# LSTM step rebuilt: gates laid along the free dimension, VectorE block transpose in place of the PE one, cell update as one fused multiply-reduce

A Trainium2 kernel in raw Bass, reviewed for correctness before it was run.

## The reference

~~~python
import numpy as np
import jax
import jax.numpy as jnp
def _softmax(x, axis=-1):
    return jax.nn.softmax(x, axis=axis)
def _gelu(x):
    return jax.nn.gelu(x, approximate=True)
def _silu(x):
    return jax.nn.silu(x)
def _sigmoid(x):
    return jax.nn.sigmoid(x)
def _layernorm(x, axis=-1, eps=1e-05):
    m = jnp.mean(x, axis=axis, keepdims=True)
    v = jnp.var(x, axis=axis, keepdims=True)
    return (x - m) / jnp.sqrt(v + eps)
def _scatter_add(tgt, idx, src, axis=0):
    return tgt.at[idx].add(src)
def _segment_sum(src, seg, n):
    return jax.ops.segment_sum(src, seg, n)
kernel_name = 'mk_cond_resid_d2_seqx_r4_0dcb30'
def setup_inputs(seed: int=0):
    np.random.seed(seed)
    _w = jnp.asarray
    def _rec_inputs():
        import jax
        import jax.numpy as jnp
        _rk = jax.random.key(seed)
        x = -0.000125 + 0.9999 * jax.random.normal(jax.random.fold_in(_rk, 1), (2, 1024, 256), jnp.float32)
        _lenS = 1024 - jax.random.randint(jax.random.fold_in(_rk, 7), (2,), 0, max(1, 1024 // 4) + 1, jnp.int32)
        _lenS2 = 1024 - jax.random.randint(jax.random.fold_in(_rk, 8), (2,), 0, max(1, 1024 // 4) + 1, jnp.int32)
        cond_1024 = -0.00493535 + 1.00056 * jax.random.normal(jax.random.fold_in(_rk, 11), (2, 256), jnp.float32)
        return (x, cond_1024)
    x, cond_1024 = _rec_inputs()
    def _L0_cond_setup():
        import jax, jax.numpy as jnp
        import numpy as np
        N, T, D, H = (64, 128, 256, 256)
        def lstm_scan(x, h0, Wx, Wh, b):
            xW = jnp.einsum('ntd,dg->ntg', x, Wx) + b
            Hdim = h0.shape[1]
            c0 = jnp.zeros_like(h0)
            def step(carry, xw_t):
                prev_h, prev_c = carry
                a = xw_t + prev_h @ Wh
                i = jax.nn.sigmoid(a[:, :Hdim])
                f = jax.nn.sigmoid(a[:, Hdim:2 * Hdim])
                o = jax.nn.sigmoid(a[:, 2 * Hdim:3 * Hdim])
                g = jnp.tanh(a[:, 3 * Hdim:])
                next_c = f * prev_c + i * g
                next_h = o * jnp.tanh(next_c)
                return ((next_h, next_c), next_h)
            _, hs = jax.lax.scan(step, (h0, c0), jnp.swapaxes(xW, 0, 1))
            return jnp.swapaxes(hs, 0, 1)
        key = jax.random.key(seed)
        k1, k2, k3, k4 = jax.random.split(key, 4)
        x = jax.random.normal(k1, (N, T, D), dtype=jnp.float32)
        h0 = jax.random.normal(k2, (N, H), dtype=jnp.float32)
        Wx = jax.random.normal(k3, (D, 4 * H), dtype=jnp.float32) / np.sqrt(D)
        Wh = jax.random.normal(k4, (H, 4 * H), dtype=jnp.float32) / np.sqrt(H)
        b = jnp.zeros((4 * H,), dtype=jnp.float32)
        return {'x': x, 'h0': h0, 'Wx': Wx, 'Wh': Wh, 'b': b}
    _L0_cond_all = _L0_cond_setup()
    _L0_cond_in = {k: v for k, v in _L0_cond_all.items() if k in ('Wx', 'Wh', 'b')}
    del _L0_cond_all
    def _L1_cond_setup():
        import jax, jax.numpy as jnp
        import numpy as np
        IN_FEATURES = 256
        OUT_FEATURES = 256
        BATCH = 32
        SEQ = 256
        EPS = 1e-08
        key = jax.random.key(seed)
        k1, k2, k3 = jax.random.split(key, 3)
        Efou = jax.random.normal(k1, (BATCH, SEQ, IN_FEATURES), dtype=jnp.float32)
        y = jax.random.normal(k2, (BATCH, IN_FEATURES), dtype=jnp.float32)
        weight = jax.random.normal(k3, (IN_FEATURES, OUT_FEATURES), dtype=jnp.float32)
        return {'Efou': Efou, 'y': y, 'weight': weight}
    _L1_cond_all = _L1_cond_setup()
    _L1_cond_in = {k: v for k, v in _L1_cond_all.items() if k in ('weight',)}
    del _L1_cond_all
    return {'x': x, 'cond_1024': cond_1024, 'L0_cond_Wx': _L0_cond_in['Wx'], 'L0_cond_Wh': _L0_cond_in['Wh'], 'L0_cond_b': _L0_cond_in['b'], 'L1_cond_weight': _L1_cond_in['weight']}
def reference(x, cond_1024, L0_cond_Wx, L0_cond_Wh, L0_cond_b, L1_cond_weight):
    import jax
    import jax.numpy as jnp
    def _L0_cond_ref(x, h0, Wx, Wh, b):
        import jax, jax.numpy as jnp
        import numpy as np
        N, T, D, H = (64, 128, 256, 256)
        def lstm_scan(x, h0, Wx, Wh, b):
            xW = jnp.einsum('ntd,dg->ntg', x, Wx) + b
            Hdim = h0.shape[1]
            c0 = jnp.zeros_like(h0)
            def step(carry, xw_t):
                prev_h, prev_c = carry
                a = xw_t + prev_h @ Wh
                i = jax.nn.sigmoid(a[:, :Hdim])
                f = jax.nn.sigmoid(a[:, Hdim:2 * Hdim])
                o = jax.nn.sigmoid(a[:, 2 * Hdim:3 * Hdim])
                g = jnp.tanh(a[:, 3 * Hdim:])
                next_c = f * prev_c + i * g
                next_h = o * jnp.tanh(next_c)
                return ((next_h, next_c), next_h)
            _, hs = jax.lax.scan(step, (h0, c0), jnp.swapaxes(xW, 0, 1))
            return jnp.swapaxes(hs, 0, 1)
        return lstm_scan(x, h0, Wx, Wh, b)
    def _L1_cond_ref(Efou, y, weight):
        import jax, jax.numpy as jnp
        import numpy as np
        IN_FEATURES = 256
        OUT_FEATURES = 256
        BATCH = 32
        SEQ = 256
        EPS = 1e-08
        scale = 1.0 / np.sqrt(np.float32(weight.shape[0]))
        ys = y * scale
        d = jax.lax.rsqrt(jnp.einsum('bi,io->bo', ys * ys, weight * weight) + EPS)
        out = jnp.einsum('bsi,io->bso', Efou * ys[:, None, :], weight) * d[:, None, :]
        return out
    x = x + _L0_cond_ref(x, cond_1024, L0_cond_Wx, L0_cond_Wh, L0_cond_b)
    x = x + _L1_cond_ref(x, cond_1024, L1_cond_weight)
    return x
_drawn_inputs = setup_inputs
def setup_inputs(seed=0):
    import zlib
    import numpy as np
    out = dict(_drawn_inputs(seed))
    spreads = {'L0_cond_b': (0.0, 0.1)}
    factors = {}
    for name, (base, spread) in spreads.items():
        noise = np.random.default_rng([zlib.crc32(name.encode()), seed]).standard_normal(out[name].shape)
        drawn = base * np.exp(spread * noise) if base else spread * noise
        out[name] = jnp.asarray(drawn.astype(out[name].dtype))
    for name, factor in factors.items():
        out[name] = (out[name] * factor).astype(out[name].dtype)
    return out
~~~

## The kernel before

This version passed the check below.

~~~python
import concourse.bass as bass
from concourse import mybir
from contextlib import ExitStack
P = 128
EPS = 1e-8
F32 = mybir.dt.float32
ACT = mybir.ActivationFunctionType
ALU = mybir.AluOpType
def build(nc, x, cond, Wx, Wh, b, w, out):
    B, SEQ, D = x.shape
    K = D // P
    G = 4
    Q = P // G
    T = 8
    ROWS = T * B
    SETS = 2
    NB = 8
    BODY = NB * T
    R = BODY
    NBODY = SEQ // BODY
    I_, F_, O_, G_ = range(G)
    NU, NF = 3 * B, 2 * B
    NT = NU + NF + B
    SEL = ([(3 * bb + 1, G_, bb) for bb in range(B)] + [(3 * bb + 2, I_, bb) for bb in range(B)]
           + [(NU + 2 * bb + 1, F_, bb) for bb in range(B)] + [(NU + NF + bb, O_, bb) for bb in range(B)])
    C0 = 3
    CELL_COLS = 16
    SCAN1_OUT = slice(C0, C0 + 2 * NU - 1, 2)
    SCAN2_IN = slice(C0 + 1, C0 + 1 + 3 * NF - 2, 3)
    CELL_IN = slice(C0 + 1, C0 + 1 + 6 * B - 5, 6)
    XSTEP = 1
    YSTEPS = list(range(2, 8))
    YDONE = YSTEPS[-1] + 1
    PRODUCTS = 2
    HEAD = 64
    PIECE = 64
    PIECES = P // PIECE
    HC = 2 * K
    ctx = ExitStack()
    with ctx:
        def sb(name, shape):
            return ctx.enter_context(nc.sbuf_tensor(name, shape, F32))
        def sem(name):
            return ctx.enter_context(nc.semaphore(name))
        wx_sb = sb("wx_sb", [P, K, G * D])
        wh_sb = sb("wh_sb", [P, K, G * D])
        bias_sb = sb("bias_sb", [P, G * D])
        ones = sb("ones", [P, Q])
        ident = sb("ident", [P, P])
        sel = sb("sel", [P, T, NT])
        xin = sb("xin", [P, D])
        xT = sb("xT", [P, K, SEQ + R, B])
        xblk = sb("xblk", [P, SETS, K, T, B])
        hst = sb("hst", [P, SETS, K, T * (Q + B)])
        xh = sb("xh", [P, K, B, R])
        gates = sb("gates", [P, K, P])
        scan1_add = sb("scan1_add", [P, NU])
        cell = sb("cell", [P, K, CELL_COLS])
        warmed = sb("warmed", [P, 1])
        tanhc = sb("tanhc", [P, K, B])
        condT = sb("condT", [P, K, B])
        ysq = sb("ysq", [P, K, B])
        yscale = sb("yscale", [P, K, B])
        w_sb = sb("w_sb", [P, K, D])
        wsq = sb("wsq", [P, K, D])
        demod = sb("demod", [P, B, D])
        wmod = sb("wmod", [P, B, K, D])
        ores = sb("ores", [P, NBODY + 1, D])
        pA = [[ctx.enter_context(nc.psum_tensor(f"pA{s}{j}", [P, 512], F32)) for j in range(K)] for s in range(SETS)]
        pT = [ctx.enter_context(nc.psum_tensor(f"pT{j}", [P, 512], F32)) for j in range(K)]
        pX = [ctx.enter_context(nc.psum_tensor(f"pX{s}", [P, 512], F32)) for s in range(2)]
        x_loaded, cond_loaded, w_loaded, wx_loaded, wh_loaded, bias_loaded, out_written = (sem(n) for n in (
            "x_loaded", "cond_loaded", "w_loaded", "wx_loaded", "wh_loaded", "bias_loaded", "out_written"))
        buffers_zeroed, ident_zeroed, ident_ready, operands_ready = (sem(n) for n in (
            "buffers_zeroed", "ident_zeroed", "ident_ready", "operands_ready"))
        ys_ready, squares_ready, demod_summed, demod_added, demod_rooted, demod_ready, wmod_ready = (sem(n) for n in (
            "ys_ready", "squares_ready", "demod_summed", "demod_added", "demod_rooted", "demod_ready", "wmod_ready"))
        x_transposed, xT_ready, xblk_ready, block_filled = (sem(n) for n in (
            "x_transposed", "xT_ready", "xblk_ready", "block_filled"))
        xh_ready, result_summed, result_ready = (sem(n) for n in ("xh_ready", "result_summed", "result_ready"))
        sums_ready = [sem(f"sums_ready{j}") for j in range(K)]
        sigmoids_ready = [sem(f"sigmoids_ready{j}") for j in range(K)]
        gates_transposed = [sem(f"gates_transposed{j}") for j in range(K)]
        u_ready = [sem(f"u_ready{j}") for j in range(K)]
        cell_ready = [sem(f"cell_ready{j}") for j in range(K)]
        cells_kept = sem("cells_kept")
        tanh_ready = [sem(f"tanh_ready{j}") for j in range(K)]
        h_ready = [sem(f"h_ready{j}") for j in range(K)]
        block = ctx.enter_context(nc.Block())
        def chunk(q, j):
            return slice(q * D + j * P, q * D + (j + 1) * P)
        def hcols(ls, j):
            blk, t = divmod(ls, T)
            return hst[:, blk % SETS, j, (Q + B) * t:(Q + B) * t + B]
        @block.sync
        def _(sp):
            def load(body):
                for bb in range(B):
                    sp.dma_start(xin[bb * R:(bb + 1) * R, :], x[bb, bass.ds(body * R, R), :]).then_inc(x_loaded, 16)
            def store(body):
                for bb in range(B):
                    sp.dma_start(out[bb, bass.ds(body * R, R), :],
                                 ores[bb * R:(bb + 1) * R, bass.ds(body + 1, 1), :].rearrange("p o d -> p (o d)")
                                 ).then_inc(out_written, 16)
            load(0)
            sp.dma_start(w_sb[:, :, :], w.rearrange("(k p) o -> p k o", p=P)).then_inc(w_loaded, 16)
            sp.dma_start(wx_sb[:, :, :], Wx.rearrange("(k p) g -> p k g", p=P)).then_inc(wx_loaded, 16)
            for body in (1, 2):
                sp.wait_ge(x_transposed, K * body)
                load(body)
            with sp.Fori(1, NBODY - 2) as it:
                sp.wait_ge(x_transposed, it * K + 2 * K)
                load(it + 2)
                sp.wait_ge(result_ready, it + 1)
                store(it - 1)
            sp.wait_ge(x_transposed, NBODY * K)
            load(NBODY - 1)
            for body in range(NBODY - 3, NBODY):
                sp.wait_ge(result_ready, body + 2)
                store(body)
            sp.wait_ge(out_written, 16 * B * NBODY)
        @block.gpsimd
        def _(pool):
            pool.memset(ident[:, :], 0.0).then_inc(ident_zeroed, 1)
            pool.wait_ge(ident_zeroed, 1)
            pool.affine_select(out=ident[:, :], in_=ident[:, :], compare_op=ALU.not_equal, fill=1.0,
                               base=0, pattern=[[-1, P]], channel_multiplier=1).then_inc(ident_ready, 1)
            for n in range(HC):
                pool.memset(xh[:, n // 2, :, n % 2 * (R // 2):(n % 2 + 1) * (R // 2)], 0.0).then_inc(xh_ready, 1)
            pool.wait_ge(xT_ready, K)
            pool.tensor_copy(xblk[:, 0, :, :, :], xT[:, :, 0:T, :]).then_inc(xblk_ready, 1)
            with pool.Fori(0, NBODY) as it:
                for n in range(NB):
                    st = n % SETS
                    blk = it * NB + n
                    pool.wait_ge(block_filled, blk + 1)
                    pool.wait_ge(xh_ready, blk * HC + HC)
                    if n == NB - 1:
                        pool.wait_ge(xT_ready, it * K + 2 * K)
                    pool.tensor_copy(xblk[:, 1 - st, :, :, :],
                                     xT[:, :, bass.ds((it * NB + (n + 1)) * T, T), :]).then_inc(xblk_ready, 1)
                    for j in range(K):
                        pool.wait_ge(h_ready[j], (it * NB + (n + 1)) * T + 1)
                    if n == 0:
                        pool.wait_ge(result_summed, it + 1)
                    for j in range(K):
                        diag = [hst[:, m, j, :].rearrange("p (t c) -> p t c", c=Q + B)[:, :, 0:B] for m in range(SETS)]
                        xhj = xh[:, j, :, n * T:(n + 1) * T].rearrange("p b t -> p t b")
                        pool.tensor_tensor(xhj[:, 0:T - 1, :], xblk[:, st, j, 0:T - 1, :],
                                           diag[st][:, 1:T, :], ALU.add).then_inc(xh_ready, 1)
                        pool.tensor_tensor(xhj[:, T - 1:T, :], xblk[:, st, j, T - 1:T, :],
                                           diag[1 - st][:, 0:1, :], ALU.add).then_inc(xh_ready, 1)
        @block.scalar
        def _(act):
            for bb in range(B):
                act.dma_start(condT[:, :, bb], cond[bb, :].rearrange("(k p) -> p k", p=P),
                              allow_slow_non_contiguous=True).then_inc(cond_loaded, 16)
            act.wait_ge(buffers_zeroed, 1)
            act.dma_start(bias_sb[0:1, :], b.rearrange("(a n) -> a n", a=1)).then_inc(bias_loaded, 16)
            act.dma_start(wh_sb[:, :, :], Wh.rearrange("(k p) g -> p k g", p=P)).then_inc(wh_loaded, 16)
            act.wait_ge(demod_added, 1)
            act.activation(demod[:, :, :], demod[:, :, :], ACT.Sqrt).then_inc(demod_rooted, 1)
            act.activation(warmed[:, :], ones[:, 0:1], ACT.Sigmoid)
            def result(slot):
                act.wait_ge(result_summed, slot + 1)
                act.activation(ores[:, bass.ds(slot, 1), :].rearrange("p o d -> p (o d)"), pX[0][:, 0:D],
                               ACT.Copy).then_inc(result_ready, 1)
            with act.Fori(0, NBODY) as it:
                i = it * BODY
                for ls in range(BODY):
                    st, t = divmod(ls, T)
                    st %= SETS
                    for j in range(K):
                        act.wait_ge(sums_ready[j], i + (ls + 1))
                        for lo in range(0, P, PIECE):
                            act.activation(gates[:, j, lo:lo + PIECE], pA[st][j][:, lo:lo + PIECE],
                                           ACT.Sigmoid).then_inc(sigmoids_ready[j], 1)
                    for j in range(K):
                        act.wait_ge(cell_ready[j], i + (ls + 1))
                        act.activation(tanhc[:, j, :], pT[j][:, NT + 1:NT + NF:2], ACT.Tanh,
                                       scale=2.0).then_inc(tanh_ready[j], 1)
                    if ls == YDONE:
                        result(it)
            result(NBODY)
        @block.tensor
        def _(pe):
            def transposes(k):
                pe.transpose(pX[1][:, k * P:(k + 1) * P], xin[:, k * P:(k + 1) * P], ident[:, :]).then_inc(x_transposed, 1)
            pe.wait_ge(ident_ready, 1)
            pe.wait_ge(x_loaded, 16 * B)
            for k in range(K):
                transposes(k)
            pe.wait_ge(squares_ready, 1)
            for bb in range(B):
                for k in range(K):
                    last = pe.matmul(pX[0][:, bb * D:(bb + 1) * D], ysq[:, k, bb:bb + 1].broadcast_to([P, P]), wsq[:, k, :],
                                     start=(k == 0), stop=(k == K - 1))
            last.then_inc(demod_summed, 1)
            def filler(bank):
                pe.matmul(pX[bank][0:Q, 3 * P:4 * P], ones[:, :], wh_sb[:, 0, 0:P], start=True, stop=True)
            def fill(st, j, part):
                for q in range(G):
                    if part == 0:
                        last = pe.matmul(pA[st][j][q * Q:(q + 1) * Q, 0:P], ones[:, :], bias_sb[:, chunk(q, j)],
                                         start=True, stop=False, skip_group_check=True)
                    else:
                        last = pe.matmul(pA[st][j][q * Q:q * Q + ROWS, 0:P], xblk[:, st, part - 1, :, :],
                                         wx_sb[:, part - 1, chunk(q, j)], start=False, stop=False, skip_group_check=True)
                return last
            FILLS = [(j, part) for j in range(K) for part in range(1 + K)]
            def rec(st, t, j, k, lo=0, hi=P):
                M = B * (t + 1)
                for q in range(G):
                    last = pe.matmul(pA[st][j][q * Q:q * Q + M, lo:hi], hst[:, st, k, Q * t:Q * t + M],
                                     wh_sb[:, k, q * D + j * P + lo:q * D + j * P + hi],
                                     start=False, stop=True, skip_group_check=True)
                return last
            pe.wait_ge(operands_ready, 4)
            pe.wait_ge(xblk_ready, 1)
            for j, part in FILLS:
                last = fill(0, j, part)
            last.then_inc(block_filled, 1)
            for _ in range(24):
                filler(1)
            LAYER = ([(k, wmod, lo) for k in range(K) for lo in range(0, D, P)] + [(k, ident, k * P) for k in range(K)])
            def layer(n):
                k, what, lo = LAYER[n]
                for bb in range(B):
                    rhs = ident[:, :] if what is ident else wmod[:, bb, k, lo:lo + P]
                    last = pe.matmul(pX[0][bb * R:(bb + 1) * R, lo:lo + P], xh[:, k, bb, :], rhs, start=(n == 0),
                                     stop=(n == len(LAYER) - 1), skip_group_check=True)
                if n == len(LAYER) - 1:
                    last.then_inc(result_summed, 1)
            with pe.Fori(0, NBODY) as it:
                i = it * BODY
                for ls in range(BODY):
                    blk, t = divmod(ls, T)
                    st = blk % SETS
                    pe.wait_ge(h_ready[0], i + (ls + 1))
                    rec(st, t, 0, 0)
                    rec(st, t, 1, 0, 0, HEAD)
                    pe.wait_ge(h_ready[1], i + (ls + 1))
                    rec(st, t, 0, 1).then_inc(sums_ready[0], 1)
                    rec(st, t, 1, 0, HEAD, P)
                    pe.wait_ge(cells_kept, i + (ls + 1))
                    rec(st, t, 1, 1).then_inc(sums_ready[1], 1)
                    for j in range(K):
                        for n in range(PIECES):
                            lo = n * PIECE
                            pe.wait_ge(sigmoids_ready[j], (i + ls) * PIECES + (n + 1))
                            last = pe.matmul(pT[j][lo:lo + PIECE, 0:NT], gates[:, j, lo:lo + PIECE], sel[:, t, :],
                                             start=True, stop=True)
                        last.then_inc(gates_transposed[j], 1)
                    work = 0
                    n = t - (T - len(FILLS))
                    if n >= 0:
                        work = 1
                        if n == 0:
                            pe.wait_ge(xblk_ready, it * NB + (blk + 2))
                        last = fill(1 - st, *FILLS[n])
                        if n == len(FILLS) - 1:
                            last.then_inc(block_filled, 1)
                    if ls == XSTEP:
                        pe.wait_ge(x_loaded, it * (16 * B) + 2 * 16 * B)
                        for k in range(K):
                            transposes(k)
                    if ls in YSTEPS:
                        work += 1
                        if ls == YSTEPS[0]:
                            pe.wait_ge(xh_ready, it * (NB * HC) + HC)
                        layer(YSTEPS.index(ls))
                    for _ in range(PRODUCTS - work):
                        filler(0 if ls < YSTEPS[0] else 1)
            pe.wait_ge(xh_ready, (NBODY * NB + 1) * HC)
            for n in range(len(LAYER)):
                layer(n)
        @block.vector
        def _(dve):
            dve.memset(bias_sb[:, :], 0.0).then_inc(buffers_zeroed, 1)
            dve.memset(ones[:, :], 1.0).then_inc(operands_ready, 1)
            dve.memset(hst[:, :, :, :], 0.0).then_inc(buffers_zeroed, 1)
            dve.memset(sel[:, :, :], 0.0).then_inc(buffers_zeroed, 1)
            dve.memset(cell[:, :, :], 0.0).then_inc(buffers_zeroed, 1)
            dve.memset(scan1_add[:, :], 0.0).then_inc(buffers_zeroed, 1)
            dve.wait_ge(buffers_zeroed, 5)
            dve.memset(scan1_add[:, 0:NU:3], 1.0)
            dve.memset(scan1_add[:, 1:NU:3], -0.5)
            dve.wait_ge(ident_ready, 1)
            for n, q, bb in SEL:
                dve.tensor_copy(sel[:, :, n], ident[:, q * Q + bb:q * Q + ROWS:B])
            def untangle(k, row):
                dve.wait_ge(x_transposed, row // R * K + K)
                dve.tensor_copy(xT[:, k, bass.ds(row, R), :].rearrange("p t b -> p b t"),
                                pX[1][:, k * P:(k + 1) * P].rearrange("p (b t) -> p b t", b=B)).then_inc(xT_ready, 1)
            for k in range(K):
                untangle(k, 0)
            dve.wait_ge(cond_loaded, 16 * B)
            dve.tensor_scalar(yscale[:, :, :], condT[:, :, :], 1.0 / D ** 0.5, None, ALU.mult).then_inc(ys_ready, 1)
            dve.wait_ge(ys_ready, 1)
            dve.tensor_tensor(ysq[:, :, :], yscale[:, :, :], yscale[:, :, :], ALU.mult)
            dve.wait_ge(w_loaded, 16)
            dve.tensor_tensor(wsq[:, :, :], w_sb[:, :, :], w_sb[:, :, :], ALU.mult).then_inc(squares_ready, 1)
            g_cols = slice(G_ * D, (G_ + 1) * D)
            dve.wait_ge(bias_loaded, 16)
            dve.tensor_scalar(bias_sb[:, g_cols], bias_sb[:, g_cols], 2.0, None, ALU.mult).then_inc(operands_ready, 1)
            dve.wait_ge(wx_loaded, 16)
            dve.tensor_scalar(wx_sb[:, :, g_cols], wx_sb[:, :, g_cols], 2.0, None, ALU.mult).then_inc(operands_ready, 1)
            dve.wait_ge(wh_loaded, 16)
            dve.tensor_scalar(wh_sb[:, :, g_cols], wh_sb[:, :, g_cols], 2.0, None, ALU.mult).then_inc(operands_ready, 1)
            dve.wait_ge(demod_summed, 1)
            dve.tensor_scalar(demod[:, :, :], pX[0][:, :].rearrange("p (b d) -> p b d", b=B), EPS, None,
                              ALU.add).then_inc(demod_added, 1)
            dve.wait_ge(demod_rooted, 1)
            dve.reciprocal(demod[:, :, :], demod[:, :, :]).then_inc(demod_ready, 1)
            dve.wait_ge(demod_ready, 1)
            for bb in range(B):
                for k in range(K):
                    dve.scalar_tensor_tensor(out=wmod[:, bb, k, :], in0=w_sb[:, k, :], scalar=yscale[:, k, bb:bb + 1],
                                             in1=demod[:, bb, :], op0=ALU.mult, op1=ALU.mult).then_inc(wmod_ready, 1)
            dve.wait_ge(wmod_ready, B * K)
            dve.memset(tanhc[:, :, :], 0.0).then_inc(cells_kept, 1)
            for j in range(K):
                dve.tensor_copy(hcols(0, j), condT[:, j, :]).then_inc(h_ready[j], 1)
            with dve.Fori(0, NBODY) as it:
                i = it * BODY
                for ls in range(BODY):
                    blk, t = divmod(ls, T)
                    if t == T - 1:
                        dve.wait_ge(xh_ready, it * (NB * HC) + (blk + 1) * HC)
                    for step, j in (("u", 0), ("cell", 0), ("u", 1), ("h", 0), ("cell", 1), ("keep", 0), ("h", 1),
                                    ("keep", 1)):
                        if step == "u":
                            dve.wait_ge(gates_transposed[j], i + (ls + 1))
                            dve.tensor_tensor_scan(cell[:, j, SCAN1_OUT], pT[j][:, 0:NU], scan1_add[:, :], 0.0,
                                                   ALU.mult, ALU.add).then_inc(u_ready[j], 1)
                        elif step == "cell":
                            dve.wait_ge(u_ready[j], i + (ls + 1))
                            dve.tensor_tensor_scan(pT[j][:, NT:NT + NF], pT[j][:, NU:NU + NF],
                                                   cell[:, j, SCAN2_IN], 0.0, ALU.mult, ALU.add).then_inc(cell_ready[j], 1)
                        elif step == "keep":
                            dve.wait_ge(cell_ready[j], i + (ls + 1))
                            keep = dve.tensor_copy(cell[:, j, CELL_IN], pT[j][:, NT + 1:NT + NF:2])
                            if j == K - 1:
                                keep.then_inc(cells_kept, 1)
                        else:
                            dve.wait_ge(tanh_ready[j], i + (ls + 1))
                            dve.tensor_tensor(hcols(ls + 1, j), tanhc[:, j, :], pT[j][:, NU + NF:NT],
                                              ALU.mult).then_inc(h_ready[j], 1)
                    if ls == XSTEP + 1:
                        for k in range(K):
                            untangle(k, (it + 1) * R)
_INS = ['x', 'cond_1024', 'L0_cond_Wx', 'L0_cond_Wh', 'L0_cond_b', 'L1_cond_weight']
_OUTS = [((2, 1024, 256), 'float32')]
def kernel(**inputs):
    import numpy as _np
    import concourse.bacc as _bacc
    from concourse import mybir as _mybir
    from concourse.bass_utils import run_bass_kernel_spmd as _run
    nc = _bacc.Bacc("TRN2", target_bir_lowering=False, num_devices=1)
    arrays, args = {}, []
    for name in _INS:
        a = _np.ascontiguousarray(inputs[name])
        arrays[f"in_{name}_dram"] = a
        args.append(nc.dram_tensor(f"in_{name}_dram", a.shape, _mybir.dt.from_np(a.dtype), kind="ExternalInput").ap())
    for i, (shape, dtype) in enumerate(_OUTS):
        dt = _mybir.dt.from_np(_np.dtype(dtype))
        args.append(nc.dram_tensor(f"out_{i}_dram", shape, dt, kind="ExternalOutput").ap())
    build(nc, *args)
    r = _run(nc, [arrays], core_ids=[0])
    got = tuple(r.results[0][f"out_{i}_dram"] for i in range(len(_OUTS)))
    return got[0]
~~~

## The change

The change shortens the recurrent chain of the LSTM. Each PSUM quadrant now holds 32 hidden units and the four gates lie side by side in the columns, so one VectorE 32×32 block transpose puts units on partitions and replaces the selection matmuls and the `pT` banks. The sigmoids land at stride 3 in a small per-batch record that also holds the cell state, a zero and -0.5. One `tensor_tensor_reduce` per batch element then forms the new cell state from four products and writes it back in place.

~~~diff
--- before.py
+++ after.py
@@ -18,24 +18,16 @@
     BODY = NB * T
     R = BODY
     NBODY = SEQ // BODY
     I_, F_, O_, G_ = range(G)
-    NU, NF = 3 * B, 2 * B
-    NT = NU + NF + B
-    SEL = ([(3 * bb + 1, G_, bb) for bb in range(B)] + [(3 * bb + 2, I_, bb) for bb in range(B)]
-           + [(NU + 2 * bb + 1, F_, bb) for bb in range(B)] + [(NU + NF + bb, O_, bb) for bb in range(B)])
-    C0 = 3
-    CELL_COLS = 16
-    SCAN1_OUT = slice(C0, C0 + 2 * NU - 1, 2)
-    SCAN2_IN = slice(C0 + 1, C0 + 1 + 3 * NF - 2, 3)
-    CELL_IN = slice(C0 + 1, C0 + 1 + 6 * B - 5, 6)
+    SRC = (F_, I_, O_, G_)
+    CELL = 16
+    AT_C, AT_ZERO, AT_HALF = 7, 8, 10
     XSTEP = 1
     YSTEPS = list(range(2, 8))
     YDONE = YSTEPS[-1] + 1
     PRODUCTS = 2
-    HEAD = 64
-    PIECE = 64
-    PIECES = P // PIECE
+    HEAD = G // 2
     HC = 2 * K
     ctx = ExitStack()
     with ctx:
         def sb(name, shape):
@@ -46,17 +38,16 @@
         wh_sb = sb("wh_sb", [P, K, G * D])
         bias_sb = sb("bias_sb", [P, G * D])
         ones = sb("ones", [P, Q])
         ident = sb("ident", [P, P])
-        sel = sb("sel", [P, T, NT])
         xin = sb("xin", [P, D])
         xT = sb("xT", [P, K, SEQ + R, B])
         xblk = sb("xblk", [P, SETS, K, T, B])
         hst = sb("hst", [P, SETS, K, T * (Q + B)])
         xh = sb("xh", [P, K, B, R])
-        gates = sb("gates", [P, K, P])
-        scan1_add = sb("scan1_add", [P, NU])
-        cell = sb("cell", [P, K, CELL_COLS])
+        turned = sb("turned", [P, K, G, Q])
+        gates = sb("gates", [P, K, B, CELL])
+        junk = sb("junk", [P, K, B, G])
         warmed = sb("warmed", [P, 1])
         tanhc = sb("tanhc", [P, K, B])
         condT = sb("condT", [P, K, B])
         ysq = sb("ysq", [P, K, B])
@@ -66,9 +57,8 @@
         demod = sb("demod", [P, B, D])
         wmod = sb("wmod", [P, B, K, D])
         ores = sb("ores", [P, NBODY + 1, D])
         pA = [[ctx.enter_context(nc.psum_tensor(f"pA{s}{j}", [P, 512], F32)) for j in range(K)] for s in range(SETS)]
-        pT = [ctx.enter_context(nc.psum_tensor(f"pT{j}", [P, 512], F32)) for j in range(K)]
         pX = [ctx.enter_context(nc.psum_tensor(f"pX{s}", [P, 512], F32)) for s in range(2)]
         x_loaded, cond_loaded, w_loaded, wx_loaded, wh_loaded, bias_loaded, out_written = (sem(n) for n in (
             "x_loaded", "cond_loaded", "w_loaded", "wx_loaded", "wh_loaded", "bias_loaded", "out_written"))
         buffers_zeroed, ident_zeroed, ident_ready, operands_ready = (sem(n) for n in (
@@ -78,18 +68,16 @@
         x_transposed, xT_ready, xblk_ready, block_filled = (sem(n) for n in (
             "x_transposed", "xT_ready", "xblk_ready", "block_filled"))
         xh_ready, result_summed, result_ready = (sem(n) for n in ("xh_ready", "result_summed", "result_ready"))
         sums_ready = [sem(f"sums_ready{j}") for j in range(K)]
-        sigmoids_ready = [sem(f"sigmoids_ready{j}") for j in range(K)]
-        gates_transposed = [sem(f"gates_transposed{j}") for j in range(K)]
-        u_ready = [sem(f"u_ready{j}") for j in range(K)]
+        turned_ready = [sem(f"turned_ready{j}") for j in range(K)]
+        gates_ready = [sem(f"gates_ready{j}") for j in range(K)]
         cell_ready = [sem(f"cell_ready{j}") for j in range(K)]
-        cells_kept = sem("cells_kept")
         tanh_ready = [sem(f"tanh_ready{j}") for j in range(K)]
         h_ready = [sem(f"h_ready{j}") for j in range(K)]
         block = ctx.enter_context(nc.Block())
-        def chunk(q, j):
-            return slice(q * D + j * P, q * D + (j + 1) * P)
+        def chunk(of, c, j, lo=0, hi=G):
+            return of.rearrange("p (g d) -> p g d", g=G)[:, lo:hi, j * P + c * Q:j * P + (c + 1) * Q]
         def hcols(ls, j):
             blk, t = divmod(ls, T)
             return hst[:, blk % SETS, j, (Q + B) * t:(Q + B) * t + B]
         @block.sync
@@ -167,19 +155,16 @@
                                ACT.Copy).then_inc(result_ready, 1)
             with act.Fori(0, NBODY) as it:
                 i = it * BODY
                 for ls in range(BODY):
-                    st, t = divmod(ls, T)
-                    st %= SETS
-                    for j in range(K):
-                        act.wait_ge(sums_ready[j], i + (ls + 1))
-                        for lo in range(0, P, PIECE):
-                            act.activation(gates[:, j, lo:lo + PIECE], pA[st][j][:, lo:lo + PIECE],
-                                           ACT.Sigmoid).then_inc(sigmoids_ready[j], 1)
+                    t = ls % T
+                    for j in range(K):
+                        act.wait_ge(turned_ready[j], i + (ls + 1))
+                        act.activation(gates[:, j, :, 0:3 * G:3].rearrange("p b g -> p g b"),
+                                       turned[:, j, :, B * t:B * (t + 1)], ACT.Sigmoid).then_inc(gates_ready[j], 1)
                     for j in range(K):
                         act.wait_ge(cell_ready[j], i + (ls + 1))
-                        act.activation(tanhc[:, j, :], pT[j][:, NT + 1:NT + NF:2], ACT.Tanh,
-                                       scale=2.0).then_inc(tanh_ready[j], 1)
+                        act.activation(tanhc[:, j, :], gates[:, j, :, AT_C], ACT.Tanh, scale=2.0).then_inc(tanh_ready[j], 1)
                     if ls == YDONE:
                         result(it)
             result(NBODY)
         @block.tensor
@@ -198,22 +183,24 @@
             last.then_inc(demod_summed, 1)
             def filler(bank):
                 pe.matmul(pX[bank][0:Q, 3 * P:4 * P], ones[:, :], wh_sb[:, 0, 0:P], start=True, stop=True)
             def fill(st, j, part):
-                for q in range(G):
+                for c in range(G):
+                    rows = slice(c * Q, (c + 1) * Q) if part == 0 else slice(c * Q, c * Q + ROWS)
+                    into = pA[st][j][rows, 0:P].rearrange("p (g u) -> p g u", g=G)
                     if part == 0:
-                        last = pe.matmul(pA[st][j][q * Q:(q + 1) * Q, 0:P], ones[:, :], bias_sb[:, chunk(q, j)],
+                        last = pe.matmul(into, ones[:, :], chunk(bias_sb[:, :], c, j),
                                          start=True, stop=False, skip_group_check=True)
                     else:
-                        last = pe.matmul(pA[st][j][q * Q:q * Q + ROWS, 0:P], xblk[:, st, part - 1, :, :],
-                                         wx_sb[:, part - 1, chunk(q, j)], start=False, stop=False, skip_group_check=True)
+                        last = pe.matmul(into, xblk[:, st, part - 1, :, :], chunk(wx_sb[:, part - 1, :], c, j),
+                                         start=False, stop=False, skip_group_check=True)
                 return last
             FILLS = [(j, part) for j in range(K) for part in range(1 + K)]
-            def rec(st, t, j, k, lo=0, hi=P):
+            def rec(st, t, j, k, lo=0, hi=G):
                 M = B * (t + 1)
-                for q in range(G):
-                    last = pe.matmul(pA[st][j][q * Q:q * Q + M, lo:hi], hst[:, st, k, Q * t:Q * t + M],
-                                     wh_sb[:, k, q * D + j * P + lo:q * D + j * P + hi],
+                for c in range(G):
+                    last = pe.matmul(pA[st][j][c * Q:c * Q + M, lo * Q:hi * Q].rearrange("p (g u) -> p g u", u=Q),
+                                     hst[:, st, k, Q * t:Q * t + M], chunk(wh_sb[:, k, :], c, j, lo, hi),
                                      start=False, stop=True, skip_group_check=True)
                 return last
             pe.wait_ge(operands_ready, 4)
             pe.wait_ge(xblk_ready, 1)
@@ -240,18 +227,10 @@
                     rec(st, t, 0, 0)
                     rec(st, t, 1, 0, 0, HEAD)
                     pe.wait_ge(h_ready[1], i + (ls + 1))
                     rec(st, t, 0, 1).then_inc(sums_ready[0], 1)
-                    rec(st, t, 1, 0, HEAD, P)
-                    pe.wait_ge(cells_kept, i + (ls + 1))
+                    rec(st, t, 1, 0, HEAD, G)
                     rec(st, t, 1, 1).then_inc(sums_ready[1], 1)
-                    for j in range(K):
-                        for n in range(PIECES):
-                            lo = n * PIECE
-                            pe.wait_ge(sigmoids_ready[j], (i + ls) * PIECES + (n + 1))
-                            last = pe.matmul(pT[j][lo:lo + PIECE, 0:NT], gates[:, j, lo:lo + PIECE], sel[:, t, :],
-                                             start=True, stop=True)
-                        last.then_inc(gates_transposed[j], 1)
                     work = 0
                     n = t - (T - len(FILLS))
                     if n >= 0:
                         work = 1
@@ -278,17 +257,11 @@
         def _(dve):
             dve.memset(bias_sb[:, :], 0.0).then_inc(buffers_zeroed, 1)
             dve.memset(ones[:, :], 1.0).then_inc(operands_ready, 1)
             dve.memset(hst[:, :, :, :], 0.0).then_inc(buffers_zeroed, 1)
-            dve.memset(sel[:, :, :], 0.0).then_inc(buffers_zeroed, 1)
-            dve.memset(cell[:, :, :], 0.0).then_inc(buffers_zeroed, 1)
-            dve.memset(scan1_add[:, :], 0.0).then_inc(buffers_zeroed, 1)
-            dve.wait_ge(buffers_zeroed, 5)
-            dve.memset(scan1_add[:, 0:NU:3], 1.0)
-            dve.memset(scan1_add[:, 1:NU:3], -0.5)
-            dve.wait_ge(ident_ready, 1)
-            for n, q, bb in SEL:
-                dve.tensor_copy(sel[:, :, n], ident[:, q * Q + bb:q * Q + ROWS:B])
+            dve.memset(gates[:, :, :, :], 0.0).then_inc(buffers_zeroed, 1)
+            dve.wait_ge(buffers_zeroed, 3)
+            dve.memset(gates[:, :, :, AT_HALF:AT_HALF + 1], -0.5)
             def untangle(k, row):
                 dve.wait_ge(x_transposed, row // R * K + K)
                 dve.tensor_copy(xT[:, k, bass.ds(row, R), :].rearrange("p t b -> p b t"),
                                 pX[1][:, k * P:(k + 1) * P].rearrange("p (b t) -> p b t", b=B)).then_inc(xT_ready, 1)
@@ -317,36 +290,33 @@
                 for k in range(K):
                     dve.scalar_tensor_tensor(out=wmod[:, bb, k, :], in0=w_sb[:, k, :], scalar=yscale[:, k, bb:bb + 1],
                                              in1=demod[:, bb, :], op0=ALU.mult, op1=ALU.mult).then_inc(wmod_ready, 1)
             dve.wait_ge(wmod_ready, B * K)
-            dve.memset(tanhc[:, :, :], 0.0).then_inc(cells_kept, 1)
             for j in range(K):
                 dve.tensor_copy(hcols(0, j), condT[:, j, :]).then_inc(h_ready[j], 1)
             with dve.Fori(0, NBODY) as it:
                 i = it * BODY
                 for ls in range(BODY):
                     blk, t = divmod(ls, T)
                     if t == T - 1:
                         dve.wait_ge(xh_ready, it * (NB * HC) + (blk + 1) * HC)
-                    for step, j in (("u", 0), ("cell", 0), ("u", 1), ("h", 0), ("cell", 1), ("keep", 0), ("h", 1),
-                                    ("keep", 1)):
-                        if step == "u":
-                            dve.wait_ge(gates_transposed[j], i + (ls + 1))
-                            dve.tensor_tensor_scan(cell[:, j, SCAN1_OUT], pT[j][:, 0:NU], scan1_add[:, :], 0.0,
-                                                   ALU.mult, ALU.add).then_inc(u_ready[j], 1)
-                        elif step == "cell":
-                            dve.wait_ge(u_ready[j], i + (ls + 1))
-                            dve.tensor_tensor_scan(pT[j][:, NT:NT + NF], pT[j][:, NU:NU + NF],
-                                                   cell[:, j, SCAN2_IN], 0.0, ALU.mult, ALU.add).then_inc(cell_ready[j], 1)
-                        elif step == "keep":
-                            dve.wait_ge(cell_ready[j], i + (ls + 1))
-                            keep = dve.tensor_copy(cell[:, j, CELL_IN], pT[j][:, NT + 1:NT + NF:2])
-                            if j == K - 1:
-                                keep.then_inc(cells_kept, 1)
-                        else:
-                            dve.wait_ge(tanh_ready[j], i + (ls + 1))
-                            dve.tensor_tensor(hcols(ls + 1, j), tanhc[:, j, :], pT[j][:, NU + NF:NT],
-                                              ALU.mult).then_inc(h_ready[j], 1)
+                    for j in range(K):
+                        dve.wait_ge(sums_ready[j], i + (ls + 1))
+                        dve.transpose(turned[:, j, :, :].rearrange("p g r -> p (g r)"),
+                                      pA[blk % SETS][j][:, 0:P]).then_inc(turned_ready[j], 1)
+                    for j in range(K):
+                        dve.wait_ge(gates_ready[j], i + (ls + 1))
+                        for b in range(B):
+                            cell = dve.tensor_tensor_reduce(
+                                out=junk[:, j, b, :], in0=gates[:, j, b, 0:4:3].unsqueeze(2).broadcast_to([P, 2, 2]),
+                                in1=gates[:, j, b, AT_C:AT_C + 4].rearrange("p (a c) -> p a c", a=2),
+                                scale=1.0, scalar=0.0, op0=ALU.mult, op1=ALU.add,
+                                accum_out=gates[:, j, b, AT_C:AT_C + 1])
+                        cell.then_inc(cell_ready[j], 1)
+                    for j in range(K):
+                        dve.wait_ge(tanh_ready[j], i + (ls + 1))
+                        dve.tensor_tensor(hcols(ls + 1, j), tanhc[:, j, :], gates[:, j, :, 6],
+                                          ALU.mult).then_inc(h_ready[j], 1)
                     if ls == XSTEP + 1:
                         for k in range(K):
                             untangle(k, (it + 1) * R)
 _INS = ['x', 'cond_1024', 'L0_cond_Wx', 'L0_cond_Wh', 'L0_cond_b', 'L1_cond_weight']
~~~

## The check

The check is the build for the chip, then a run in the instruction-level simulator with its race detector on. The run must end, and the outputs must be finite and agree with the reference within bounds. The ways it can end:

A. it passes
B. a data race: two accesses to the same memory (SBUF, PSUM or DRAM) that nothing orders, a PSUM bank conflict among them
C. a semaphore race: a wait that different increments can meet, or an increment or clear that is not ordered with a wait and can change what the wait sees
D. deadlock or hang: instructions wait on each other for ever, whether the build finds the cycle, the simulator stops, or the run times out
E. NaN or inf turns up in an output or on the way
F. wrong values: finite, but they differ from the reference by more than the check allows
G. a read of memory that was never written or still holds another tile's data, or an access out of bounds
H. the build refuses the kernel: no space, an operand or instruction that the hardware rules do not allow, or a check of the builder such as low-precision accumulation
I. the chip stops the program with an error

## The review, before the run

**PSUM layout.** `fill` and `rec` write `pA[st][j][c*Q + r, g*Q + u]`, with r = B*t + b. `chunk` selects column g*256 + j*128 + c*32 + u of the weights. The block transpose moves this to partition c*32 + u, column g*32 + r. `turned[:, j, g, B*t:B*(t+1)]` is therefore gate g of unit j*128 + c*32 + u for both batch elements. The Trainium skill (VectorE page) describes exactly such a grid of independently transposed blocks. The bias fill writes all 32 rows of every quadrant, so the 128×128 read covers only written data.

**Order on `pA`.**
- The transpose waits on `sums_ready[j]`, which is incremented after the last `rec`.
- The next write to either bank follows `h_ready[0]`. DVE issues that h only after waiting on both `gates_ready`, and so after both transposes.
- `fill(1 - st, ...)` touches the other set, last read one block earlier.
- PE writing `pA[st][1]` while DVE reads `pA[st][0]` uses separate banks. Safe.

**`turned`, `gates`, `tanhc`.**
- ACT's sigmoids wait on `turned_ready[j]`. That transpose needed `sums_ready`, which needed both `h_ready` values of the previous step, so earlier reads of columns 0, 3, 6, 7 and 9 are finished.
- The cell write to column 7 follows the previous tanh through `tanh_ready`.
- Only the second batch element's reduce increments `cell_ready`. In-order completion covers the first, as it did for `ysq` before `squares_ready`.
- `tanhc` lost its memset but is written before it is read.

**Counts.**
- `buffers_zeroed` gets three increments (`bias_sb`, `hst`, `gates`) and the wait asks for 3.
- `turned_ready`, `gates_ready`, `cell_ready` and `tanh_ready` each rise by one per step and j, against i + ls + 1.
- `h_ready` starts at one.
- Removing `cells_kept` is sound, since `pT` is gone. No wait cycle found.

**`pX`.** Steps 2 to 7 have work = 2 and so no fillers, which keeps PE off `pX[1]` around `untangle`. The result copy at step 8 is separated from the fillers of the next trip. Safe.

**Build.** `junk[:, j, b, :]` is [P, 4] while both inputs are [P, 2, 2]. Element counts agree, but a strict shape check would refuse this. The fp32 transpose from PSUM and `accum_out` overlapping an input are further small risks. The input is read before the accumulator is written out, so the values are unaffected.

**Gate order: the place that deserves least trust.** `SRC = (F_, I_, O_, G_)` is defined, but no line uses it. `Wx`, `Wh` and `b` are still loaded whole in the reference's order i, f, o, g, and `chunk` takes gates straight through `[:, lo:hi, ...]`. The activation `gates[:, j, :, 0:3 * G:3].rearrange("p b g -> p g b")` does not permute either.

The record therefore holds i at 0, f at 3, o at 6, c at 7, zero at 8, sigmoid(2g) at 9 and -0.5 at 10. The reduce takes `in0=gates[:, j, b, 0:4:3]` = (i, f), each repeated twice. It multiplies this by columns 7 to 10 = ((c, 0), (s, -0.5)).

The sum is i·c + f·(s − 0.5). The reference, with c stored halved, needs f·c + i·(s − 0.5). The layout is right only if f comes first, which is what `SRC` spells out. Input and forget gates are swapped.

o at column 6, the doubled g columns at `G_ * D` and `scale=2.0` are all consistent, so nothing undoes the swap. At step 0, with c = 0, the kernel gives f·(s − 0.5) instead of i·(s − 0.5). Preactivations combine unit-variance x and h0 projections, so i and f often differ by tenths. The error feeds back through 1024 steps and goes directly into the residual. Everything stays bounded, so no NaN or inf.

Chances: A 3%, B 3%, C 1%, D 1%, E 1%, F 81%, G 1%, H 8%, I 1%.

Forecast: F

## The result

The version gave wrong values.

~~~text
output 0 (2, 1024, 256): relative error 1.259e-01 (under 2e-2 is asked for); farthest at (0, 240, 29): 2.1091275215148926 for 0.6941903829574585
~~~

## The repair

A later version passed the same check. Against the failing version:

~~~diff
--- before.py
+++ after.py
@@ -19,9 +19,8 @@
     R = BODY
     NBODY = SEQ // BODY
     I_, F_, O_, G_ = range(G)
-    SRC = (F_, I_, O_, G_)
     CELL = 16
-    AT_C, AT_ZERO, AT_HALF = 7, 8, 10
+    AT_G, AT_HALF, AT_C = 9, 10, 11
     XSTEP = 1
     YSTEPS = list(range(2, 8))
     YDONE = YSTEPS[-1] + 1
@@ -308,7 +307,7 @@
                         for b in range(B):
                             cell = dve.tensor_tensor_reduce(
                                 out=junk[:, j, b, :], in0=gates[:, j, b, 0:4:3].unsqueeze(2).broadcast_to([P, 2, 2]),
-                                in1=gates[:, j, b, AT_C:AT_C + 4].rearrange("p (a c) -> p a c", a=2),
+                                in1=gates[:, j, b, AT_G:AT_G + 4].rearrange("p (a c) -> p a c", a=2),
                                 scale=1.0, scalar=0.0, op0=ALU.mult, op1=ALU.add,
                                 accum_out=gates[:, j, b, AT_C:AT_C + 1])
                         cell.then_inc(cell_ready[j], 1)
~~~

## Which parts matter

Each of these was run through the same check:

- only the part of the repair at lines 22 to 24 (from `SRC = (F_, I_, O_, G_)`) of the failing version: gave wrong values ("output 0 (2, 1024, 256): relative error 1.948e-01 (under 2e-2 is asked for); farthest at (1, 546, 194): 1.042677640914917 for -0.4944990277290344")

## Why

**The fault.** The reduce pairs the input and forget gates with the wrong operands. Weights and biases stay in the reference's order i, f, o, g, and `chunk` passes gates straight through with `[:, lo:hi, ...]`. The sigmoid write `gates[:, j, :, 0:3 * G:3].rearrange("p b g -> p g b")` keeps that order. Each record therefore holds i at column 0, f at 3, o at 6 and s = sigmoid(2g) at 9.

The constants `AT_C, AT_ZERO, AT_HALF = 7, 8, 10` put the cell state c at 7, zero at 8 and -0.5 at 10.

The instruction takes `in0=gates[:, j, b, 0:4:3].unsqueeze(2).broadcast_to([P, 2, 2])`, which is ((i, i), (f, f)). It takes `in1=gates[:, j, b, AT_C:AT_C + 4]`, columns 7 to 10, which is ((c, 0), (s, -0.5)). The sum of products is i·c + f·(s − 0.5).

The kernel stores half the reference's cell, as `scale=2.0` in the tanh shows. Since tanh(g) = 2·sigmoid(2g) − 1, the halved update must be f·c + i·(s − 0.5). The kernel computes it with i and f exchanged.

At step 0, c is zero and the kernel forms f·(s − 0.5) instead of i·(s − 0.5). The wrong h feeds every later step and also enters `xh`, on which the second layer works. All gates are sigmoids and tanh bounds h, so the output stays finite. This fits the message: relative error 1.259e-01 against the 2e-2 asked for, with no NaN or inf. The message names only the farthest point, (0, 240, 29); it does not show where the error starts.

**The repair.** It leaves i before f and moves the cell state behind the candidate instead. With `AT_G, AT_HALF, AT_C = 9, 10, 11` and `in1=gates[:, j, b, AT_G:AT_G + 4]`, the second operand is columns 9 to 12, ((s, -0.5), (c, 0)). The zero at column 12 comes from the memset of `gates`, and `CELL = 16` has room for it. The sum is i·(s − 0.5) + f·c. The accumulator output and the tanh input both name `AT_C`, so they follow the move to column 11. This cures the arithmetic, because it makes the sum the reference's.

**Which lines count.** The constant change and the `in1` change belong together. The run with only the constants gave 1.948e-01. There `in1` starts at 11 and reads columns 11 to 14, which are c and three zeros. The sum is i·c, and c starts at zero, so by the code c stays zero and every h that a step produces is zero; only the initial h, taken from `condT`, is not. The LSTM's contribution then disappears, which fits a larger error than the swap gives.

The `in1` line alone was not run; by the code, `AT_G` would have no definition. `AT_HALF` keeps its value 10. Deleting `SRC` does nothing, since no line reads it, and the same holds for `AT_ZERO`. The changes from the passing kernel that the repair leaves alone, such as the block transpose, the `pA` layout, the smaller set of semaphores and the `[P, 4]` `junk` output, all passed in the repaired version.

**Not settled.** Reordering the gates so that f comes first, with the old constants kept, should also work by the same sum; it was not run. No run printed the intermediate cell state, so the swap at step 0 is worked out from the code.

## On a chip

Yes: a chip would be expected to produce the same kind of wrong output, and the swap itself would raise no error, because the operands themselves name the wrong columns and no timing or checker rule is involved. This rests on the code; nothing shown ran on a chip.

## The review in hindsight

The forecast and the cause were both right. The step that decided it was writing out the record column by column from the sigmoid's destination and multiplying the two access patterns element by element, to reach "The sum is i·c + f·(s − 0.5)" and set it against the reference's update. The unused `SRC` told the review where to look, and checking `Wx`, `Wh`, `b`, `chunk` and the activation for a permutation closed the way out.

One sentence is narrower than it sounds: "The layout is right only if f comes first". That holds for the columns 7 to 10 as the failing version used them. The repair kept i first and moved the cell state behind the candidate, so the pairing could be put right from either operand.

The doubts about the `[P, 4]` `junk` shape, the fp32 transpose and the overlapping `accum_out` came to nothing in this check: the failing version was built and ran to a comparison, and the repaired version passed with all three in place.

## What to carry to other kernels

When a fused multiply-reduce replaces separate steps, write out both operands' access patterns element by element, with the quantity each column holds, and compare the sum with the reference's formula. Where two gates have the same shape and range, a swap can stay finite, as it did here, where the comparison with the reference showed it. A declared order that no line reads, like `SRC` here, is a reason to find out which order the data really has. A record's column constants and the slices that read it must move together: moving only the constants here raised the error from 1.259e-01 to 1.948e-01.
